# A change to a kernel

A Trainium2 kernel in raw Bass. Each change is traced through the code before it is run; then its result is given, and at the end why.

## The inputs

From the reference program:

~~~python
kernel_name = 'mk_cond_seq_d1_seqx_r2_d9c5c8'
~~~

The reference program's inputs, by name, type and shape:

~~~text
x: float32 [2, 2048, 512]
cond_1024: float32 [2, 512]
L0_cond_Wc: float32 [512, 3072]
L0_cond_bc: float32 [3072]
L0_cond_Wq: float32 [512, 512]
L0_cond_bq: float32 [512]
L0_cond_Wk: float32 [512, 512]
L0_cond_bk: float32 [512]
L0_cond_Wv: float32 [512, 512]
L0_cond_bv: float32 [512]
L0_cond_Wo: float32 [512, 512]
L0_cond_bo: float32 [512]
L0_cond_W1: float32 [512, 2048]
L0_cond_b1: float32 [2048]
L0_cond_W2: float32 [2048, 512]
L0_cond_b2: float32 [512]
~~~

## The kernel

This version passes the check below. Parts that the changes do not touch are left out, as marked.

~~~python
import concourse.bass as bass
from concourse import mybir
from contextlib import ExitStack
F32 = mybir.dt.float32
F32R = mybir.dt.float32r
ALU = mybir.AluOpType
ACT = mybir.ActivationFunctionType
AX = mybir.AxisListType
P = 128
B, S, H = 2, 2048, 512
NH = 16
DH = H // NH
MLP = 4 * H
EPS = 1e-5
KT = H // P
HPG = P // DH
G = NH // HPG
TOK = 512
TT = TOK // P
NBLK = B * S // TOK
BPB = S // TOK
NKT = S // P
MT = MLP // P
ROW_BC, ROW_BQ, ROW_BK, ROW_BV, ROW_B1, ROW_C = 0, 6 * KT, 7 * KT, 8 * KT, 9 * KT, 9 * KT + MT
ROWS = ROW_C + B * KT
SCALE_MSA, SHIFT_MSA, SCALE_MLP, SHIFT_MLP = 0, KT, 2 * KT, 3 * KT
G_MSA, GBO, G_MLP, GB2 = range(4)
class Space:
    def __init__(self, nc, ctx, name):
        self.parts = ctx.enter_context(nc.sbuf_tensor(f"{name}_parts", [P, KT, TOK], F32R))
        size = KT * TOK * 4
        self.plain = nc.alloc_sbuf_tensor_at(f"{name}_plain", [P, KT, TOK], F32, offset=nc.sbuf_base - size)
class Shared:
    def __init__(self, nc, ctx):
        def sb(name, shape):
            return ctx.enter_context(nc.sbuf_tensor(name, shape, F32))
# ... lines 37 to 43 left out
        self.q_parts = nc.dram_tensor("q_parts", [B * G, P, 2, S], F32, kind="Internal").ap()
        self.k_parts = nc.dram_tensor("k_parts", [B * G, P, 2, S], F32, kind="Internal").ap()
        self.v_rows = nc.dram_tensor("v_rows", [B * S, H], F32, kind="Internal").ap()
        self.inv_rows = nc.dram_tensor("inv_rows", [HPG, TOK], F32, kind="Internal").ap()
        self.y_cols = nc.dram_tensor("y_cols", [B * G, P, S], F32, kind="Internal").ap()
class Late:
    def __init__(self, nc, ctx):
        self.space = [Space(nc, ctx, f"late{n}") for n in range(3)]
        self.wo = ctx.enter_context(nc.sbuf_tensor("wo", [P, KT, H], F32))
def load_stacked(sp, dst, src, parts, group, tok, done):
    for r, part in enumerate(parts):
        sp.dma_start(dst[r * DH:(r + 1) * DH, :, :].bitcast(F32),
                     src[bass.ds(group, 1), :, part, tok:tok + TOK].rearrange("a (h c) n -> c (a h) n", c=DH)).then_inc(done, 16)
def project(nc, sh, x, c, Wc, bc, Wq, bq, Wk, bk, Wv, bv, b1, bo, b2):
    with ExitStack() as ctx:
        def sb(name, shape, dt=F32):
            return ctx.enter_context(nc.sbuf_tensor(name, shape, dt))
        def pb(name, shape):
            return ctx.enter_context(nc.psum_tensor(name, shape, F32))
        def sem(name):
            return ctx.enter_context(nc.semaphore(name))
# ... lines 65 to 108 left out
        PER_BLOCK = 2 * G + TT
        N_QK = 2 * G
        PARTS = (0, 1, 3, 4, 2, 5)
        RESULTS = (0, 1, 2, 3, 4, 6, 8)
        ROWS_AT = ((0, 2), (1, 3), (2, 4), (3, 5))
        RESULT_AT = ((1, 2, 0), (2, 3, 0), (3, 4, 0), (4, 4, 1), (5, 5, 0), (6, 5, 1))
# ... lines 115 to 121 left out
            def load_wc(e):
                sp.dma_start(wc[:, e % 2, :, :], wc_parts[PARTS[e]]).then_inc(wc_in[e], 16)
# ... lines 124 to 179 left out
            def root(k):
                pool.wait_ge(stats_ready, k + 1)
                pool.tensor_tensor(rstd[:, :], var_eps[:, :], neg_half[:, :], ALU.pow).then_inc(rstd_ready, 1)
# ... lines 183 to 190 left out
            def after(ins):
                steps[0] += 1
                ins.then_inc(dve, 1)
                v.wait_ge(dve, steps[0])
# ... lines 195 to 211 left out
            def split_xm(k, q):
                v.wait_ge(mm_done, PER_BLOCK * (k - 1) + 1) if not isinstance(k, int) or k > 1 else None
                for t in range(KT):
                    v.wait_ge(t_taken, 2 + KT * k + t + 1)
                    v.tensor_copy(xm_hi[:, q, t, :], xm[:, t % 2, :]).then_inc(hi_step, 1)
                    v.wait_ge(hi_step, KT * k + t + 1)
                    v.tensor_tensor(xm_lo[:, q, t, :], xm[:, t % 2, :], xm_hi[:, q, t, :].bitcast(F32),
                                    ALU.subtract).then_inc(xm_split, 1)
            def split_qk(k, ms):
                for m in ms:
                    v.wait_ge(mm_taken, 4 + PER_BLOCK * k + m + 1)
                    v.wait_ge(qk_stored[m % 4], 16 * (k * N_QK // 4 + m // 4) + 1)
                    v.tensor_copy(qk_out[:, m % 4, 0, :], qk[:, m % 2, :]).then_inc(qk_hi_step, 1)
                    v.wait_ge(qk_hi_step, N_QK * k + m + 1)
                    v.tensor_tensor(qk_out[:, m % 4, 1, :], qk[:, m % 2, :], qk_out[:, m % 4, 0, :].bitcast(F32),
                                    ALU.subtract).then_inc(qk_split, 1)
# ... lines 228 to 236 left out
            def mod_columns(e, column, one):
                v.wait_ge(g_done, RESULTS[e] + 1)
                part = PARTS[e]
                for b in range(B):
                    last = v.tensor_tensor(sh.mod[:, b, column:column + KT], g_bank[:, :].rearrange("p (t b) -> p b t", t=H // 2)[:, b, 0:KT],
                                           sh.vecs[:, ROW_BC + part * KT:ROW_BC + (part + 1) * KT], ALU.add)
                if one:
                    after(last)
                    last = v.tensor_scalar(sh.mod[:, :, column:column + KT], sh.mod[:, :, column:column + KT], 1.0, None, ALU.add)
                last.then_inc(g_taken, 1)
            def gate(e, b):
                wide, gate, bias = ((0, G_MSA, GBO), (1, G_MLP, GB2))[e - 4]
                v.wait_ge(wide_in, 16 * 4)
                v.wait_ge(g_done, RESULTS[e] + b + 1)
                after(v.tensor_tensor(sh.gates[:, b, gate, :], g_bank[:, :], bc_wide[:, wide, :], ALU.add))
                v.tensor_tensor(sh.gates[:, b, bias, :], sh.gates[:, b, gate, :], bc_wide[:, 2 + wide, :], ALU.mult).then_inc(g_taken, 1)
            def result(e, b):
                if e == 2:
                    mod_columns(e, SHIFT_MLP, False)
                elif e == 3:
                    mod_columns(e, SCALE_MLP, True)
                else:
                    gate(e, b)
            def high_w(n):
                v.wait_ge(w_in[n], 16)
                return v.tensor_copy(w_hi[:, n, :, :], w_raw[n])
            mod_columns(0, SHIFT_MSA, False)
            high_w(0).then_inc(w_hi_ready, 1)
            mod_columns(1, SCALE_MSA, True)
            split_xm(0, 0)
            for n in (1, 2):
                after(high_w(n))
                v.tensor_tensor(w_lo[:, n, :, :], w_raw[n], w_hi[:, n, :, :].bitcast(F32), ALU.subtract).then_inc(w_split[n], 1)
            def body(k, i, q, has_next):
                if has_next:
                    norm(k + 1, i + q, 1 - q)
                split_qk(k, range(N_QK // 2))
                if has_next:
                    split_xm(k + 1, 1 - q)
                split_qk(k, range(N_QK // 2, N_QK))
            with v.Fori(0, NBLK // 2 - 1) as i:
                for q in range(2):
                    body(2 * i + q, i, q, True)
            body(NBLK - 2, NBLK // 2 - 1, 0, True)
            for m in range(N_QK):
                split_qk(NBLK - 1, (m,))
                for at, e, b in RESULT_AT:
                    if at == m:
                        result(e, b)
        @block.scalar
        def _(act):
            act.wait_ge(vecs_ready, 1)
            act.wait_ge(const_ready, 5)
            act.activation(c_silu[:, :, 0:B], sh.vecs[:, ROW_C:ROWS].rearrange("p (b s) -> p s b", s=KT), ACT.Silu).then_inc(silu_ready, 1)
            def take_rows(e):
                act.wait_ge(c_done, e + 1)
                if e >= 2:
                    act.wait_ge(g_done, RESULTS[e - 1])
                act.activation(c_part[:, e % 2, :], c_bank[:, :], ACT.Copy).then_inc(c_taken, 1)
            def modulate(k, b, t0=0):
                for t in range(KT):
                    act.wait_ge(t_done, KT * k + t + 1)
                    act.wait_ge(xm_split, KT * k + t + 1)
                    act.activation(xm[:, t % 2, :], t_bank[t % 2][:, :], ACT.Identity,
                                   scale=sh.mod[:, bass.ds(b, 1), SCALE_MSA + t].rearrange("p a -> p (a)"),
                                   bias=sh.mod[:, bass.ds(b, 1), SHIFT_MSA + t].rearrange("p a -> p (a)")).then_inc(t_taken, 1)
            def take_qk(k, ms):
                for m in ms:
                    act.wait_ge(mm_done, 1 + PER_BLOCK * k + m + 1)
                    act.wait_ge(qk_split, N_QK * k + m + 1)
                    g = m // 2
                    if m % 2 == 0:
                        ins = act.activation(qk[:, 0, :], mm_bank[m % 4][:, :], ACT.Identity,
                                             scale=1.0 / DH, bias=sh.bq_scaled[:, g:g + 1])
                    else:
                        ins = act.activation(qk[:, 1, :], mm_bank[m % 4][:, :], ACT.Identity,
                                             bias=sh.vecs[:, ROW_BK + g:ROW_BK + g + 1])
                    ins.then_inc(mm_taken, 1)
            def body(k, next_b, has_next):
                if not has_next:
                    for m in range(N_QK // 2):
                        take_qk(k, (m,))
                        for at, e in ROWS_AT:
                            if at == m:
                                take_rows(e)
                else:
                    take_qk(k, range(N_QK // 2))
                if has_next:
                    modulate(k + 1, next_b)
                take_qk(k, range(N_QK // 2, N_QK))
                for t in range(TT):
                    act.wait_ge(mm_done, 1 + PER_BLOCK * k + N_QK + t + 1)
                    act.wait_ge(v_stored[t % 2], 16 * (k * TT // 2 + t // 2) + 1)
                    act.activation(v_out[:, t % 2, :], mm_bank[(N_QK + t) % 4][:, :], ACT.Copy).then_inc(mm_taken, 1)
            take_rows(0)
            take_rows(1)
            act.wait_ge(g_taken, 2)
            modulate(0, 0)
            with act.Fori(0, NBLK // 2 - 1) as i:
                for q in range(2):
                    body(2 * i + q, (2 * i + q + 1) // BPB, True)
            body(NBLK - 2, B - 1, True)
            body(NBLK - 1, 0, False)
        @block.tensor
        def _(pe):
            pe.wait_ge(rows_in, 16 * 6)
            pe.wait_ge(const_ready, 5)
            pe.transpose(c_bank[:, 0:ROWS], rows[:, :], sh.ident[0:ROWS, 0:ROWS]).then_inc(rows_t, 1)
            def part_rows(e):
                pe.wait_ge(wc_in[e], 16)
                if e:
                    pe.wait_ge(c_taken, e)
                for s in range(KT):
                    last = pe.matmul(c_bank[s * P // KT:(s + 1) * P // KT, :], c_silu[:, s, :], wc[:, e % 2, s, :], start=True, stop=True)
                last.then_inc(c_done, 1)
            def part_columns(e):
                pe.wait_ge(c_taken, e + 1)
                if e:
                    pe.wait_ge(g_taken, RESULTS[e])
                for t in range(KT):
                    last = pe.matmul(g_bank[:, t * B:(t + 1) * B], c_part[:, e % 2, t * P:(t + 1) * P], select[:, :], start=True, stop=True)
                last.then_inc(g_done, 1)
            def part_wide(e, b):
                pe.wait_ge(c_taken, e + 1)
                pe.wait_ge(g_taken, RESULTS[e] + b)
                pe.matmul(g_bank[:, :], select_wide[:, b, :], c_part[:, e % 2, :], start=True, stop=True).then_inc(g_done, 1)
            def transposes(k, q):
                pe.wait_ge(xn_ready, k + 1)
                for t in range(KT):
                    pe.wait_ge(t_taken, KT * k + t + 1)
                    for s in range(TT):
                        last = pe.transpose(t_bank[t % 2][:, s * P:(s + 1) * P], xb[:, q, s, t * P:(t + 1) * P], sh.ident[:, :])
                    last.then_inc(t_done, 1)
            def three(bank, hi_l, lo_l, hi_r, lo_r):
                for t in range(KT):
                    pe.matmul(bank, hi_l(t), hi_r(t), start=(t == 0), stop=False)
                    pe.matmul(bank, hi_l(t), lo_r(t), start=False, stop=False)
                    last = pe.matmul(bank, lo_l(t), hi_r(t), start=False, stop=(t == KT - 1))
                last.then_inc(mm_done, 1)
            def products(k, q, ms):
                for m in ms:
                    pe.wait_ge(mm_taken, PER_BLOCK * k + m + 1)
                    pe.wait_ge(w_split[m % 2 if m < N_QK else 2], 1)
                    bank = mm_bank[m % 4][:, :]
                    if m < N_QK:
                        n, g = m % 2, m // 2
                        three(bank, lambda t: w_hi[:, n, t, g * P:(g + 1) * P], lambda t: w_lo[:, n, t, g * P:(g + 1) * P],
                              lambda t: xm_hi[:, q, t, :], lambda t: xm_lo[:, q, t, :])
                    else:
                        s = m - N_QK
                        three(bank, lambda t: xm_hi[:, q, t, s * P:(s + 1) * P], lambda t: xm_lo[:, q, t, s * P:(s + 1) * P],
                              lambda t: w_hi[:, 2, t, :], lambda t: w_lo[:, 2, t, :])
            def body(k, q, has_next):
                pe.wait_ge(xm_split, 2 + KT * (k + 1))
                products(k, q, range(N_QK // 2))
                if has_next:
                    transposes(k + 1, 1 - q)
                products(k, q, range(N_QK // 2, PER_BLOCK))
            pe.wait_ge(silu_ready, 1)
            part_rows(0)
            pe.wait_ge(select_ready, 1)
            part_columns(0)
            part_rows(1)
            part_columns(1)
            transposes(0, 0)
            with pe.Fori(0, NBLK // 2 - 1) as i:
                for q in range(2):
                    body(2 * i + q, q, True)
            body(NBLK - 2, 0, True)
            pe.wait_ge(xm_split, 2 + KT * NBLK)
            for m in range(PER_BLOCK):
                products(NBLK - 1, 1, (m,))
                for at, e in ROWS_AT:
                    if at == m:
                        part_rows(e)
                for at, e, b in RESULT_AT:
                    if at == m:
                        part_columns(e) if e < 4 else part_wide(e, b)
STACK = 3 * DH
Q_PARTS, K_PARTS = (0, 0, 1), (0, 1, 0)
N_IT = B * G * BPB
N_MAX = BPB * HPG * TT
CHUNK = TOK // P
N_PAIR = NKT // 2
def attend(nc, sh, late, x, Wo, W1):
    with ExitStack() as ctx:
        def sb(name, shape, dt=F32):
            return ctx.enter_context(nc.sbuf_tensor(name, shape, dt))
        def pb(name, shape):
            return ctx.enter_context(nc.psum_tensor(name, shape, F32))
        def sem(name):
            return ctx.enter_context(nc.semaphore(name))
        km_space, qm_space = [*sh.space[1:3], *late.space[0:2]], [sh.space[0], late.space[2]]
        km = [t.parts for t in km_space]
        ks = sb("ks", [STACK + 1, HPG, S], F32R)
        qm = [t.parts for t in qm_space]
        qs = [sb(f"qs{u}", [STACK + 1, HPG, TOK], F32R) for u in range(2)]
        vs = sb("vs", [P, NKT, P])
        probs = sb("probs", [P, 4, HPG, TOK])
        pair_sum = sb("pair_sum", [P, 2, 2, HPG, TOK])
        part_max = sb("part_max", [P, 2, HPG * TT, BPB])
        neg_max = sb("neg_max", [P, HPG * TT])
        neg_max_row = sb("neg_max_row", [HPG * TT, P], F32R)
        y_raw = sb("y_raw", [P, 2, TOK])
        d_raw, inv = sb("d_raw", [P, TOK]), sb("inv", [P, TOK])
        d_small, inv_small = sb("d_small", [P, HPG * TOK // P]), sb("inv_small", [P, HPG * TOK // P])
        y_out = sb("y_out", [P, 2, TOK])
        s_bank = [pb(f"s_bank{n}", [P, TOK]) for n in range(3)]
        y_bank = pb("y_bank", [P, TOK])
        d_bank = pb("d_bank", [P, TOK])
        m_bank = [pb(f"m_bank{n}", [P, TOK]) for n in range(3)]
        km_in = [sem(f"km_in{c}") for c in range(BPB)]
        ks_in = [sem(f"ks_in{c}") for c in range(BPB)]
        v_in = [sem(f"v_in{c}") for c in range(BPB)]
        qm_in = [sem(f"qm_in{u}") for u in range(2)]
        qs_in = [sem(f"qs_in{u}") for u in range(2)]
        row_in = [sem(f"row_in{u}") for u in range(2)]
        ones_row = sem("ones_row")
        s_done, p_done, av_done, pair_ready, d_done = sem("s_done"), sem("p_done"), sem("av_done"), sem("pair_ready"), sem("d_done")
        quad_low, quad_high, pair_low = sem("quad_low"), sem("quad_high"), sem("pair_low")
        y_taken, d_taken, y_normed, inv_ready = sem("y_taken"), sem("d_taken"), sem("y_normed"), sem("inv_ready")
        d_moved, small_ready, inv_stored, inv_in = sem("d_moved"), sem("small_ready"), sem("inv_stored"), sem("inv_in")
        y_stored = [sem(f"y_stored{u}") for u in range(2)]
        m_done, m_taken, neg_ready = sem("m_done"), sem("m_taken"), sem("neg_ready")
        wo_in, next_in = sem("wo_in"), sem("next_in")
        LEAD = 12
        N_QUAD, N_SC = N_PAIR // 2, HPG * NKT
        M_USES = N_MAX + 1
        BEFORE = 2
        def place(i, n):
            return n + (1 if n >= BEFORE or (isinstance(i, int) and i == 0) else 0)
        def place_transposed(i):
            return 0 if isinstance(i, int) and i == N_IT - 1 else BEFORE
        def max_done(i, n):
            return M_USES * i + place(i, n)
        def transposed_done(i):
            return M_USES * (i + 1) + place_transposed(i)
        TAKEN = 3
        def before(at):
            return 2 if at < 2 else 3
        block = ctx.enter_context(nc.Block())
        @block.sync
        def _(sp):
            def load_km(group, c):
                load_stacked(sp, km[c], sh.k_parts, K_PARTS, group, c * TOK, km_in[c])
            def load_ks(group, c):
                load_stacked(sp, ks[:, :, c * TOK:(c + 1) * TOK], sh.k_parts, K_PARTS, group, c * TOK, ks_in[c])
            def load_v(group, c):
                row, col = sp.snap(group // G * S + c * TOK), sp.snap(group % G * P)
                sp.dma_start(vs[:, c * CHUNK:(c + 1) * CHUNK, :],
                             sh.v_rows[bass.ds(row, TOK), bass.ds(col, P)].rearrange("(t p) n -> p t n", p=P)).then_inc(v_in[c], 16)
            def load_qm(group, qt):
                u = qt % 2
                load_stacked(sp, qm[u], sh.q_parts, Q_PARTS, group, qt * TOK, qm_in[u])
            def load_qs(group, qt):
                u = qt % 2
                load_stacked(sp, qs[u], sh.q_parts, Q_PARTS, group, qt * TOK, qs_in[u])
            def load_row(u):
                sp.dma_start(qs[u][STACK:STACK + 1, :, :].rearrange("a h n -> a (h n)").bitcast(F32),
                             neg_max_row[:, :].bitcast(F32)).then_inc(row_in[u], 16)
            def iteration(group, qt, last_group):
                i = BPB * group + qt
                following = [(group + (qt + d) // BPB, (qt + d) % BPB) for d in (1, 2)]
                there = [not (last_group and qt + d >= BPB) for d in (1, 2)]
                if there[1]:
                    sp.wait_ge(m_done, max_done(i, N_MAX - 1))
                    load_qm(*following[1])
                if there[0]:
                    sp.wait_ge(s_done, 1 + N_SC * i)
                    load_qs(*following[0])
                for c in range(BPB - 1 if qt == BPB - 1 else BPB):
                    if qt == BPB - 2 and not last_group:
                        sp.wait_ge(m_done, max_done(i + 1, HPG * TT * (c + 1) - 1))
                        load_km(group + 1, c)
                    if qt == BPB - 1 and not last_group:
                        sp.wait_ge(s_done, 1 + N_SC * i + HPG * CHUNK * (c + 1))
                        load_ks(group + 1, c)
                        sp.wait_ge(av_done, 4 + NKT * i + CHUNK * (c + 1))
                        load_v(group + 1, c)
                if there[0]:
                    sp.wait_ge(m_taken, TAKEN + transposed_done(i + 1))
                    load_row((qt + 1) % 2)
                if qt == BPB - 1 and not last_group:
                    c = BPB - 1
                    sp.wait_ge(s_done, 1 + N_SC * (i + 1))
                    load_ks(group + 1, c)
                    sp.wait_ge(av_done, 4 + NKT * (i + 1))
                    load_v(group + 1, c)
            for c in (2, 3):
                load_km(0, c)
            load_qm(0, 1)
            load_qs(0, 0)
            for c in range(BPB):
                load_ks(0, c)
                load_v(0, c)
            sp.dma_start(late.wo[:, :, :], Wo.rearrange("(t p) n -> p t n", p=P)).then_inc(wo_in, 16)
            sp.wait_ge(m_taken, TAKEN + transposed_done(0))
            load_row(0)
            with sp.Fori(0, B * G - 1) as group:
                for qt in range(BPB):
                    iteration(group, qt, False)
            for qt in range(BPB - 1):
                iteration(B * G - 1, qt, True)
            sp.wait_ge(m_done, max_done(N_IT - 1, N_MAX - 1))
            for c in range(BPB):
                cols = slice(c * MLP // 4, (c + 1) * MLP // 4)
                sp.dma_start(km_space[c].plain[:, :, :], W1[:, cols].rearrange("(t p) n -> p t n", p=P)).then_inc(next_in, 16)
            sp.wait_ge(y_stored[0], 1 + 16 * ((G - 1) * BPB // 2 + 1))
            sp.dma_start(qm_space[0].plain[:, :, :], sh.y_cols[0:G, :, 0:TOK].rearrange("g p n -> p g n")).then_inc(next_in, 16)
            sp.dma_start(qm_space[1].plain[:, :, :], x[0, 0:TOK, :].rearrange("(t p) d -> p t d", p=P)).then_inc(next_in, 16)
            iteration(B * G - 1, BPB - 1, True)
            sp.wait_ge(next_in, 16 * (BPB + 2))
            sp.wait_ge(wo_in, 16)
            for u in range(2):
                sp.wait_ge(y_stored[u], 1 + 16 * N_IT // 2)
        @block.gpsimd
        def _(pool):
            for s, n in ((s_done, 1), (p_done, 2), (av_done, 4), (pair_ready, 2), (d_done, 2), (y_taken, 1),
                         (d_taken, 1), (y_normed, 2), (m_taken, TAKEN), (d_moved, 1), (inv_stored, 1), (inv_in, 1),
                         (y_stored[0], 1), (y_stored[1], 1)):
                pool.sem_inc(s, n)
            for s in (km_in[0], km_in[1], qm_in[0]):
                pool.sem_inc(s, 16 * 3)
            pool.memset(ks[STACK:STACK + 1, :, :].bitcast(F32), 1.0).then_inc(ones_row, 1)
            def body(i, last):
                for j in range(N_PAIR):
                    q, half = j // 2, j % 2
                    if half == 0:
                        pool.wait_ge(d_done, N_QUAD * i + q + 1)
                    for r in (1,) if last else (0, 1):
                        pool.wait_ge(p_done, 2 + N_SC * i + HPG * (2 * j + 1) + 2 * r + 2)
                        ins = pool.tensor_tensor(pair_sum[:, q % 2, half, 2 * r:2 * r + 2, :], probs[:, 2 * j % 4, 2 * r:2 * r + 2, :],
                                                 probs[:, (2 * j + 1) % 4, 2 * r:2 * r + 2, :], ALU.add)
                    ins.then_inc(pair_ready, 1)
                    if half == 1:
                        pool.wait_ge(pair_ready, 2 + N_PAIR * i + j + 1)
                        pool.tensor_tensor(pair_sum[:, q % 2, 0, 2:4, :], pair_sum[:, q % 2, 0, 2:4, :],
                                           pair_sum[:, q % 2, 1, 2:4, :], ALU.add).then_inc(quad_high, 1)
            with pool.Fori(0, N_IT - 1) as i:
                body(i, False)
            body(N_IT - 1, True)
        @block.scalar
        def _(act):
            def take_y(i, u):
                act.wait_ge(av_done, 4 + NKT * (i + 1))
                act.wait_ge(y_normed, i + 1)
                act.activation(y_raw[:, u, :], y_bank[:, :], ACT.Copy).then_inc(y_taken, 1)
            def take_sums(i):
                act.wait_ge(d_done, 2 + N_QUAD * (i + 1))
                act.wait_ge(d_moved, 16 * i + 1)
                act.activation(d_raw[:, :], d_bank[:, :], ACT.Copy).then_inc(d_taken, 1)
            def move_sums(i):
                act.wait_ge(d_taken, 1 + i + 1)
                act.dma_start(d_small[:, :], d_raw[0:P:DH, :]).then_inc(d_moved, 16)
            def store_inv(i):
                act.wait_ge(small_ready, i + 1)
                act.wait_ge(inv_in, 16 * i + 1)
                act.dma_start(sh.inv_rows, inv_small[:, :]).then_inc(inv_stored, 16)
            def load_inv(i):
                act.wait_ge(inv_stored, 16 * (i + 1) + 1)
                act.wait_ge(y_normed, 2 + i)
                act.dma_start(inv[:, :], sh.inv_rows.rearrange("h (a n) -> h a n", a=1).broadcast_to([HPG, DH, TOK])).then_inc(inv_in, 16)
            def store_y(i, u):
                group, tok = act.snap(i // BPB), act.snap(i % BPB * TOK)
                act.wait_ge(y_normed, 2 + i + 1)
                act.dma_start(sh.y_cols[bass.ds(group, 1), :, bass.ds(tok, TOK)].rearrange("a p n -> p (a n)"),
                              y_out[:, u, :]).then_inc(y_stored[u], 16)
            def body(i, u, has_prev, last=False):
                for t in range(NKT):
                    for h in range(HPG):
                        act.wait_ge(s_done, 1 + N_SC * i + HPG * t + h + 1)
                        if h == 0:
                            act.wait_ge(av_done, NKT * i + t + 1)
                            act.wait_ge(pair_ready, N_PAIR * i + t // 2 + 1)
                            if last and t >= 4:
                                act.wait_ge(pair_low, t // 2 - 1)
                        act.activation(probs[:, t % 4, h, :], s_bank[(HPG * t + h) % 3][:, :], ACT.Exp).then_inc(p_done, 1)
                    if t == 0 and has_prev:
                        take_y(i - 1, 1 - u)
                    if t == 4 and has_prev:
                        take_sums(i - 1)
                    if t == 5 and has_prev:
                        move_sums(i - 1)
                    if t == 8 and has_prev:
                        store_inv(i - 1)
                    if t == 10 and has_prev:
                        load_inv(i - 1)
                    if t == 14 and has_prev:
                        store_y(i - 1, 1 - u)
            body(0, 0, False)
            with act.Fori(0, N_IT // 2 - 2) as j:
                body(2 * j + 1, 1, True)
                body(2 * j + 2, 0, True)
            for i in range(N_IT - 3, N_IT):
                body(i, i % 2, True, i == N_IT - 1)
            take_y(N_IT - 1, 1)
            take_sums(N_IT - 1)
            store_y(N_IT - 1, 1)
        @block.vector
        def _(v):
            def maximum(i, u, n):
                c, hs = n // (HPG * TT), n % (HPG * TT)
                v.wait_ge(m_done, max_done(i, n))
                v.tensor_reduce(part_max[:, u, hs, c:c + 1], m_bank[place(i, n) % 3][:, :], AX.X, ALU.max).then_inc(m_taken, 1)
            def negative(i, u):
                v.wait_ge(m_taken, TAKEN + max_done(i, N_MAX - 1))
                v.tensor_reduce(neg_max[:, :], part_max[:, u, :, :], AX.X, ALU.max, negate=True).then_inc(neg_ready, 1)
            def as_row(i, row_before=None):
                v.wait_ge(m_done, transposed_done(i))
                if row_before is not None:
                    v.wait_ge(*row_before)
                v.tensor_copy(neg_max_row[:, :], m_bank[place_transposed(i) % 3][0:HPG * TT, 0:P]).then_inc(m_taken, 1)
            def quad(i, q):
                v.wait_ge(pair_ready, 2 + N_PAIR * i + 2 * q + 2)
                v.tensor_tensor(pair_sum[:, q % 2, 0, 0:2, :], pair_sum[:, q % 2, 0, 0:2, :],
                                pair_sum[:, q % 2, 1, 0:2, :], ALU.add).then_inc(quad_low, 1)
            QUAD_AT, INVERT_AT, NORMALISE_AT = (44, 60, 10, 28), 40, 62
            QUARTER = TOK // 4
            def invert_small(i):
                v.wait_ge(d_moved, 16 * (i + 1) + 1)
                v.wait_ge(inv_stored, 16 * i + 1)
                v.reciprocal(inv_small[:, :], d_small[:, :]).then_inc(small_ready, 1)
            def invert_last(n):
                if n == 0:
                    v.wait_ge(d_taken, 1 + N_IT)
                s = slice(n * QUARTER, (n + 1) * QUARTER)
                v.reciprocal(inv[:, s], d_raw[:, s]).then_inc(inv_ready, 1)
            def normalise(i, u, inv_there):
                v.wait_ge(y_taken, 1 + i + 1)
                v.wait_ge(y_stored[u], 16 * (i // 2) + 1)
                v.wait_ge(*inv_there)
                v.tensor_tensor(y_out[:, u, :], y_raw[:, u, :], inv[:, :], ALU.mult).then_inc(y_normed, 1)
            def body(i, u, has_prev, ahead):
                after = {(1, QUAD_AT[0]): [lambda: quad(i, 0)], (1, QUAD_AT[1]): [lambda: quad(i, 1)], (2, QUAD_AT[2]): [lambda: quad(i, 2)]}
                if has_prev:
                    after[1, QUAD_AT[3]] = [lambda: quad(i - 1, 3)]
                    after[1, INVERT_AT] = [lambda: invert_small(i - 1)]
                    after[1, NORMALISE_AT] = [lambda: normalise(i - 1, 1 - u, (inv_in, 16 * i + 1))]
                def step(d, n):
                    if d <= ahead:
                        maximum(i + d, (u + d) % 2, n)
                    for work in after.get((d, n), ()):
                        work()
                for n in range(LEAD, N_MAX):
                    step(1, n)
                if ahead >= 1:
                    negative(i + 1, 1 - u)
                if ahead >= 2:
                    for n in range(BEFORE):
                        step(2, n)
                if ahead >= 1:
                    as_row(i + 1, (row_in[u], 16 * (i // 2 + 1)))
                for n in range(BEFORE if ahead >= 2 else 0, LEAD):
                    step(2, n)
            for n in range(N_MAX):
                maximum(0, 0, n)
            negative(0, 0)
            for n in range(BEFORE):
                maximum(1, 1, n)
            as_row(0)
            for n in range(BEFORE, LEAD):
                maximum(1, 1, n)
            body(0, 0, False, 2)
            with v.Fori(0, N_IT // 2 - 2) as j:
                body(2 * j + 1, 1, True, 2)
                body(2 * j + 2, 0, True, 2)
            for i in range(N_IT - 3, N_IT - 1):
                body(i, i % 2, True, N_IT - 1 - i)
            def last_pair(j):
                q, half = j // 2, j % 2
                v.wait_ge(p_done, 2 + N_SC * (N_IT - 1) + HPG * (2 * j + 1) + 2)
                v.wait_ge(d_done, N_QUAD * (N_IT - 1) + q + 1)
                v.tensor_tensor(pair_sum[:, q % 2, half, 0:2, :], probs[:, 2 * j % 4, 0:2, :], probs[:, (2 * j + 1) % 4, 0:2, :],
                                ALU.add).then_inc(pair_low, 1)
            def last_quad(q):
                for j in (2 * q, 2 * q + 1):
                    last_pair(j)
                v.wait_ge(pair_low, 2 * q + 2)
                quad(N_IT - 1, q)
            quad(N_IT - 2, 3)
            last_quad(0)
            invert_small(N_IT - 2)
            last_quad(1)
            last_quad(2)
            normalise(N_IT - 2, 0, (inv_in, 16 * (N_IT - 1) + 1))
            last_quad(3)
            for n in range(4):
                invert_last(n)
            normalise(N_IT - 1, 1, (inv_ready, 4))
        @block.tensor
        def _(pe):
            def max_product(i, u, n):
                c, h, s = n // (HPG * TT), n // TT % HPG, n % TT
                if n == 0:
                    pe.wait_ge(qm_in[u], 16 * 3 * (i // 2 + 1))
                if n % (HPG * TT) == 0:
                    pe.wait_ge(km_in[c], 16 * 3 * (i // BPB + 1))
                pe.wait_ge(m_taken, TAKEN + max_done(i, n) - before(place(i, n)))
                pe.matmul(m_bank[place(i, n) % 3][:, :], qm[u][0:STACK, h, s * P:(s + 1) * P], km[c][0:STACK, h, :],
                          start=True, stop=True).then_inc(m_done, 1)
            def max_transpose(i):
                pe.wait_ge(neg_ready, i + 1)
                pe.wait_ge(m_taken, TAKEN + transposed_done(i) - before(place_transposed(i)))
                pe.transpose(m_bank[place_transposed(i) % 3][0:HPG * TT, 0:P], neg_max[:, :], sh.ident[:, :]).then_inc(m_done, 1)
            def scores(i, u, t, h):
                if h == 0 and t % CHUNK == 0:
                    pe.wait_ge(ks_in[t // CHUNK], 16 * 3 * (i // BPB + 1))
                n = HPG * t + h
                pe.wait_ge(p_done, 2 + N_SC * i + n + 1 - (1 if n == 0 else 3))
                pe.matmul(s_bank[n % 3][:, :], ks[:, h, t * P:(t + 1) * P], qs[u][:, h, :], start=True, stop=True).then_inc(s_done, 1)
            def times_v(i, t):
                if t % CHUNK == 0:
                    pe.wait_ge(v_in[t // CHUNK], 16 * (i // BPB + 1))
                if t == 0:
                    pe.wait_ge(y_taken, i + 1)
                pe.wait_ge(p_done, 2 + N_SC * i + HPG * (t + 1))
                for h in range(HPG):
                    last = pe.matmul(y_bank[h * DH:(h + 1) * DH, :], vs[:, t, h * DH:(h + 1) * DH], probs[:, t % 4, h, :],
                                     start=(t == 0), stop=(t == NKT - 1))
                last.then_inc(av_done, 1)
            def sums(i, q):
                if q == 0:
                    pe.wait_ge(d_taken, i + 1)
                pe.wait_ge(quad_low, N_QUAD * i + q + 1)
                pe.wait_ge(quad_high, N_QUAD * i + q + 1)
                for h in range(HPG):
                    last = pe.matmul(d_bank[h * DH:(h + 1) * DH, :], sh.ones[:, 0:DH], pair_sum[:, q % 2, 0, h, :],
                                     start=(q == 0), stop=(q == N_QUAD - 1))
                last.then_inc(d_done, 1)
            LATE = 2
            def body(i, u, has_prev, ahead):
                pe.wait_ge(qs_in[u], 16 * 3 * (i // 2 + 1))
                pe.wait_ge(row_in[u], 16 * (i // 2 + 1))
                left = []
                if ahead >= 1:
                    left = [lambda n=n: max_product(i + 1, 1 - u, n) for n in range(LEAD, N_MAX)]
                if ahead >= 2:
                    left += [lambda n=n: max_product(i + 2, u, n) for n in range(BEFORE)]
                if ahead >= 1:
                    left += [lambda: None] * (BEFORE if ahead == 1 else 0) + [lambda: max_transpose(i + 1)]
                if ahead >= 2:
                    left += [lambda n=n: max_product(i + 2, u, n) for n in range(BEFORE, LEAD)]
                def some_more(n):
                    for step in left[:n]:
                        step()
                    del left[:n]
                for t in range(NKT):
                    for h in range(HPG):
                        scores(i, u, t, h)
                        some_more(1)
                    if t > 0:
                        times_v(i, t - 1)
                    elif has_prev:
                        times_v(i - 1, NKT - 1)
                    if t % 4 == 0:
                        q = t // 4 - LATE
                        if q >= 0:
                            sums(i, q)
                        elif has_prev:
                            sums(i - 1, N_QUAD + q)
                some_more(len(left))
            for n in range(N_MAX):
                max_product(0, 0, n)
            for n in range(BEFORE):
                max_product(1, 1, n)
            max_transpose(0)
            for n in range(BEFORE, LEAD):
                max_product(1, 1, n)
            pe.wait_ge(ones_row, 1)
            body(0, 0, False, 2)
            with pe.Fori(0, N_IT // 2 - 2) as j:
                body(2 * j + 1, 1, True, 2)
                body(2 * j + 2, 0, True, 2)
            for i in range(N_IT - 3, N_IT):
                body(i, i % 2, True, min(2, N_IT - 1 - i))
            times_v(N_IT - 1, NKT - 1)
            for q in range(N_QUAD - LATE, N_QUAD):
                sums(N_IT - 1, q)
def feed_forward(nc, sh, late, x, W2, out):
    with ExitStack() as ctx:
        def sb(name, shape, dt=F32):
            return ctx.enter_context(nc.sbuf_tensor(name, shape, dt))
        def pb(name, shape):
            return ctx.enter_context(nc.psum_tensor(name, shape, F32))
        def sem(name):
            return ctx.enter_context(nc.semaphore(name))
        w1_raw = [t.plain for t in (*sh.space[1:3], *late.space[0:2])]
        w2_raw = sb("w2_raw", [P, MT, H])
        w1_hi, w1_lo = sb("w1_hi", [P, 2, KT, P], F32R), sb("w1_lo", [P, 2, KT, P], F32R)
        w2_hi, w2_lo = sb("w2_hi", [P, 2, H], F32R), sb("w2_lo", [P, 2, H], F32R)
        wo_hi, wo_lo = sb("wo_hi", [P, KT, H], F32R), sb("wo_lo", [P, KT, H], F32R)
        yb = sh.space[0].plain
        y_hi, y_lo = sb("y_hi", [P, KT, TOK], F32R), sb("y_lo", [P, KT, TOK], F32R)
        xb = [late.space[2].plain, sb("xb2", [P, TT, H])]
        stats, mv = sb("stats2", [P, TT, 6]), sb("mv2", [P, TT, 2])
        var_eps, rstd, neg_half = sb("var_eps2", [P, TT]), sb("rstd2", [P, TT]), sb("neg_half2", [P, TT])
        xn = late.wo
        xm = sb("xm2", [P, KT, TOK])
        xm_hi, xm_lo = sb("xm2_hi", [P, KT, TOK], F32R), sb("xm2_lo", [P, KT, TOK], F32R)
        h = sb("h", [P, 2, TOK])
        h_hi, h_lo = sb("h_hi", [P, 2, TOK], F32R), sb("h_lo", [P, 2, TOK], F32R)
        gated = sb("gated", [P, TT, H])
        acc_bank = [pb(f"acc_bank{t}", [P, H]) for t in range(TT)]
        up_bank = [pb(f"up_bank{n}", [P, TOK]) for n in range(2)]
        o_bank = pb("o_bank", [P, H])
        t_bank = pb("t_bank", [P, TOK])
        w2_in = [sem(f"w2_in{c}") for c in range(4)]
        y_in = [sem(f"y_in{g}") for g in range(G)]
        first_o, first_t = acc_bank, [up_bank[0], t_bank, o_bank, up_bank[1]]
        x_in = [sem(f"x2_in{q}") for q in range(2)]
        stored = [sem(f"stored{q}") for q in range(2)]
        wo_hi_ready, wo_split, half_ready = sem("wo_hi_ready"), sem("wo_split"), sem("half_ready")
        y_biased, y_split, y_hi_step = sem("y_biased"), sem("y_split"), sem("y_hi_step")
        x_biased, wo_done, wo_taken, gated_step, x1_step = sem("x_biased"), sem("wo_done"), sem("wo_taken"), sem("gated_step"), sem("x1_step")
        norm_step, stats_seen, stats_ready, rstd_ready, xn_ready, x1_biased = (
            sem("norm_step2"), sem("stats_seen2"), sem("stats_ready2"), sem("rstd_ready2"), sem("xn_ready2"), sem("x1_biased"))
        t_done, t_taken, xm_hi_step, xm_split = sem("t_done2"), sem("t_taken2"), sem("xm_hi_step"), sem("xm_split2")
# ... lines 854 to 859 left out
        def gate(b, which):
            return sh.gates[:, bass.ds(b, 1), which, :].rearrange("p a n -> p (a n)")
        @block.sync
        def _(sp):
            def load_y(k):
                group, tok = sp.snap(k // BPB * G), sp.snap(k % BPB * TOK)
                for g in range(G):
                    sp.dma_start(yb[:, g, :], sh.y_cols[bass.ds(group + g, 1), :, bass.ds(tok, TOK)].rearrange("a p n -> p (a n)")).then_inc(y_in[g], 16)
# ... lines 868 to 873 left out
            def body(k, i, q, load_next):
                if load_next:
                    sp.wait_ge(y_split, KT * (k + 2))
                    load_y(k + 2)
                for t in range(TT):
                    sp.wait_ge(out_ready, TT * k + t + 1)
                    sp.dma_start(out_blocks[k, t], xb[q][:, t, :]).then_inc(stored[q], 16)
                if load_next:
                    sp.wait_ge(stored[q], 16 * TT * (i + 1))
                    sp.dma_start(xb[q][:, :, :], x_blocks[k + 2]).then_inc(x_in[q], 16)
# ... lines 884 to 899 left out
            def bias_x(i, q, b, t):
                if t == 0:
                    pool.wait_ge(x_in[q], 16 * (i + 1))
                pool.tensor_tensor(xb[q][:, t, :], xb[q][:, t, :], gate(b, GBO), ALU.add).then_inc(x_biased, 1)
            def root(k):
                pool.wait_ge(stats_ready, k + 1)
                pool.tensor_tensor(rstd[:, :], var_eps[:, :], neg_half[:, :], ALU.pow).then_inc(rstd_ready, 1)
            def bias_x1(k, q, b, t):
                if t == 0:
                    pool.wait_ge(xn_ready, k + 1)
                pool.tensor_tensor(xb[q][:, t, :], xb[q][:, t, :], gate(b, GB2), ALU.add).then_inc(x1_biased, 1)
            def split_w1(n, j):
                pool.wait_ge(w1_hi_ready, n + 1)
                pool.tensor_tensor(w1_lo[:, j % 2, :, :], w1_raw[j * 4 // MT][:, :, j % (MT // 4) * P:(j % (MT // 4) + 1) * P], w1_hi[:, j % 2, :, :].bitcast(F32),
                                   ALU.subtract).then_inc(w1_split, 1)
            def split_w2(n, j):
                pool.wait_ge(w2_hi_ready, n + 1)
                pool.tensor_tensor(w2_lo[:, j % 2, :], w2_raw[:, j, :], w2_hi[:, j % 2, :].bitcast(F32), ALU.subtract).then_inc(w2_split, 1)
# ... lines 918 to 948 left out
            def split_y(k, gs=range(G)):
                v.wait_ge(wo_done, TT * k + 1)
                for g in gs:
                    v.wait_ge(y_biased, G * k + g + 1)
                    v.tensor_copy(y_hi[:, g, :], yb[:, g, :]).then_inc(y_hi_step, 1)
                    v.wait_ge(y_hi_step, G * k + g + 1)
                    v.tensor_tensor(y_lo[:, g, :], yb[:, g, :], y_hi[:, g, :].bitcast(F32), ALU.subtract).then_inc(y_split, 1)
            def residual(k, q, b, t, bank=o_bank):
                n = TT * k + t
                v.wait_ge(wo_done, 1 + n + 1)
                v.tensor_tensor(gated[:, t, :], bank[:, :], gate(b, G_MSA), ALU.mult).then_inc(wo_taken, 1)
                v.wait_ge(wo_taken, 1 + n + 1)
                v.wait_ge(x_biased, n + 1)
                v.tensor_tensor(xb[q][:, t, :], xb[q][:, t, :], gated[:, t, :], ALU.add).then_inc(x1_step, 1)
                v.wait_ge(x1_step, n + 1)
                v.bn_stats(stats[:, t, :], xb[q][:, t, :]).then_inc(norm_step, 1)
            def variance(k):
                v.wait_ge(norm_step, (TT + 1) * k + TT)
                v.sem_inc(stats_seen, 1)
                for t in range(TT):
                    last = v.bn_aggr(mv[:, t, :], stats[:, t, :])
                last.then_inc(norm_step, 1)
                v.wait_ge(norm_step, (TT + 1) * (k + 1))
                v.tensor_scalar(var_eps[:, :], mv[:, :, 1], EPS, None, ALU.add).then_inc(stats_ready, 1)
            def normalise(k, q):
                v.wait_ge(rstd_ready, k + 1)
                for t in range(TT):
                    last = v.tensor_scalar(xn[:, t, :], xb[q][:, t, :], mv[:, t, 0:1], rstd[:, t:t + 1], ALU.subtract, ALU.mult)
                last.then_inc(xn_ready, 1)
            def split_xm(k):
                v.wait_ge(up_done, MT * k + 2)
                for t in range(KT):
                    v.wait_ge(t_taken, 1 + KT * k + t + 1)
                    v.tensor_copy(xm_hi[:, t, :], xm[:, t, :]).then_inc(xm_hi_step, 1)
                    v.wait_ge(xm_hi_step, KT * k + t + 1)
                    v.tensor_tensor(xm_lo[:, t, :], xm[:, t, :], xm_hi[:, t, :].bitcast(F32), ALU.subtract).then_inc(xm_split, 1)
            def high_w1(n, j):
                v.wait_ge(up_done, n + 1)
                v.tensor_copy(w1_hi[:, j % 2, :, :], w1_raw[j * 4 // MT][:, :, j % (MT // 4) * P:(j % (MT // 4) + 1) * P]).then_inc(w1_hi_ready, 1)
            def high_w2(n, j):
                v.wait_ge(w2_in[j * 4 // MT], 16)
                v.wait_ge(down_done, n + 1)
                v.tensor_copy(w2_hi[:, j % 2, :], w2_raw[:, j, :]).then_inc(w2_hi_ready, 1)
            def split_h(n, j):
                v.wait_ge(up_taken, 2 + n + 1)
                v.wait_ge(down_done, n + 1)
                v.tensor_copy(h_hi[:, j % 2, :], h[:, j % 2, :]).then_inc(h_hi_step, 1)
                v.wait_ge(h_hi_step, n + 1)
                v.tensor_tensor(h_lo[:, j % 2, :], h[:, j % 2, :], h_hi[:, j % 2, :].bitcast(F32), ALU.subtract).then_inc(h_split, 1)
            def result_gated(k, b):
                v.wait_ge(down_done, 2 + MT * (k + 1))
                for t in range(TT):
                    v.tensor_tensor(gated[:, t, :], acc_bank[t][:, :], gate(b, G_MLP), ALU.mult).then_inc(acc_taken, 1)
            def result(k, q):
                v.wait_ge(x1_biased, TT * (k + 1))
                v.wait_ge(acc_taken, 4 + TT * (k + 1))
                for t in range(TT):
                    v.tensor_tensor(xb[q][:, t, :], xb[q][:, t, :], gated[:, t, :], ALU.add).then_inc(out_ready, 1)
            def parts_for(k, j, more_w1=True, more_w2=True):
                n = MT * k + j
                split_h(n, j)
                if more_w1:
                    high_w1(n + 2, (j + 2) % MT)
                if more_w2:
                    high_w2(n + 1, (j + 1) % MT)
# ... lines 1014 to 1051 left out
            def bias_y(k):
                for g in range(G):
                    act.wait_ge(y_in[g], 16 * (k + 1))
                    act.activation(yb[:, g, :], yb[:, g, :], ACT.Identity, bias=sh.vecs[:, ROW_BV + g:ROW_BV + g + 1]).then_inc(y_biased, 1)
            def modulate(k, b, t, bank=t_bank):
                act.wait_ge(t_done, KT * k + t + 1)
                act.wait_ge(xm_split, KT * k + t + 1)
                act.activation(xm[:, t, :], bank[:, :], ACT.Identity,
                               scale=sh.mod[:, bass.ds(b, 1), SCALE_MLP + t].rearrange("p a -> p (a)"),
                               bias=sh.mod[:, bass.ds(b, 1), SHIFT_MLP + t].rearrange("p a -> p (a)")).then_inc(t_taken, 1)
            def gelu(n, j):
                act.wait_ge(up_done, 2 + n + 1)
                act.wait_ge(h_split, n + 1)
                act.activation(h[:, j % 2, :], up_bank[j % 2][:, :], ACT.Gelu, bias=sh.vecs[:, ROW_B1 + j:ROW_B1 + j + 1]).then_inc(up_taken, 1)
            def body(k, next_b, has_next):
                for j in range(MT):
                    gelu(MT * k + j, j)
                    if has_next and j == 0:
                        bias_y(k + 1)
                    if has_next and 10 <= j < 10 + KT:
                        modulate(k + 1, next_b, j - 10)
# ... lines 1073 to 1082 left out
            def three(bank, first, last, hi_l, lo_l, hi_r, lo_r):
                pe.matmul(bank, hi_l, hi_r, start=first, stop=False)
                pe.matmul(bank, hi_l, lo_r, start=False, stop=False)
                return pe.matmul(bank, lo_l, hi_r, start=False, stop=last)
            def project_out(k, t, bank=None):
                if bank is None:
                    bank = o_bank
                    pe.wait_ge(wo_taken, TT * k + t + 1)
                s = slice(t * P, (t + 1) * P)
                for g in range(G):
                    if t == 0:
                        pe.wait_ge(y_split, G * k + g + 1)
                    last = three(bank[:, :], g == 0, g == G - 1, y_hi[:, g, s], y_lo[:, g, s], wo_hi[:, g, :], wo_lo[:, g, :])
                last.then_inc(wo_done, 1)
            def transposes(k, t, bank=None):
                if t == 0:
                    pe.wait_ge(xn_ready, k + 1)
                if bank is None:
                    bank = t_bank
                    pe.wait_ge(t_taken, KT * k + t + 1)
                for s in range(TT):
                    last = pe.transpose(bank[:, s * P:(s + 1) * P], xn[:, s, t * P:(t + 1) * P], sh.ident[:, :])
                last.then_inc(t_done, 1)
            def up(k, j):
                n = MT * k + j
                pe.wait_ge(w1_split, n + 1)
                pe.wait_ge(up_taken, n + 1)
                for t in range(KT):
                    if j == 0:
                        pe.wait_ge(xm_split, 4 + KT * k + t + 1)
                    last = three(up_bank[j % 2][:, :], t == 0, t == KT - 1, w1_hi[:, j % 2, t, :], w1_lo[:, j % 2, t, :],
                                 xm_hi[:, t, :], xm_lo[:, t, :])
                last.then_inc(up_done, 1)
            def down(k, j):
                n = MT * k + j
                pe.wait_ge(w2_split, n + 1)
                pe.wait_ge(h_split, 2 + n + 1)
                for t in range(TT):
                    if j == 0:
                        pe.wait_ge(acc_taken, TT * k + t + 1)
                    s = slice(t * P, (t + 1) * P)
                    last = three(acc_bank[t][:, :], j == 0, j == MT - 1, h_hi[:, j % 2, s], h_lo[:, j % 2, s],
                                 w2_hi[:, j % 2, :], w2_lo[:, j % 2, :])
                last.then_inc(down_done, 1)
            def body(k, has_next):
                for j in range(MT):
                    up(k, j)
                    if j:
                        down(k, j - 1)
                    if has_next and 3 <= j < 3 + TT:
                        project_out(k + 1, j - 3)
                    if has_next and 10 <= j < 10 + KT:
                        transposes(k + 1, j - 10)
                down(k, MT - 1)
# ... lines 1137 to 1146 left out
def program(nc, x, cond, Wc, bc, Wq, bq, Wk, bk, Wv, bv, Wo, bo, W1, b1, W2, b2, out):
    with ExitStack() as ctx:
        sh = Shared(nc, ctx)
        project(nc, sh, x, cond, Wc, bc, Wq, bq, Wk, bk, Wv, bv, b1, bo, b2)
        late = Late(nc, ctx)
        attend(nc, sh, late, x, Wo, W1)
        feed_forward(nc, sh, late, x, W2, out)
_INS = ["x", "cond_1024"] + ["L0_cond_" + n for n in "Wc bc Wq bq Wk bk Wv bv Wo bo W1 b1 W2 b2".split()]
def kernel(**inputs):
# ... lines 1156 to 1160 left out
    for name in _INS:
        a = np.ascontiguousarray(inputs[name])
        arrays[f"in_{name}"] = a
        args.append(nc.dram_tensor(f"in_{name}", a.shape, mybir.dt.from_np(a.dtype), kind="ExternalInput").ap())
    out = nc.dram_tensor("out", (B, S, H), F32, kind="ExternalOutput").ap()
# ... lines 1166 to 1169 left out
~~~

## The check

Each version is built for the chip and then run in the instruction-level simulator with its race detector on. The run must end, and the outputs must be finite and agree with the reference within bounds. A version can fail by a data race, a semaphore race, a deadlock, NaN or inf, wrong values, a read of memory that it has not written, or a refusal by the build. The simulator fills memory that was never written with NaN and refuses most reads of bytes that still belong to an earlier tile.

## Change 1, to the kernel above

~~~diff
--- before.py
+++ after.py
@@ -650,7 +650,7 @@
                 v.wait_ge(pair_ready, 2 + N_PAIR * i + 2 * q + 2)
                 v.tensor_tensor(pair_sum[:, q % 2, 0, 0:2, :], pair_sum[:, q % 2, 0, 0:2, :],
                                 pair_sum[:, q % 2, 1, 0:2, :], ALU.add).then_inc(quad_low, 1)
-            QUAD_AT, INVERT_AT, NORMALISE_AT = (44, 60, 10, 28), 40, 62
+            QUAD_AT, INVERT_AT, NORMALISE_AT = (44, 60, 10, 28), 44, 62
             QUARTER = TOK // 4
             def invert_small(i):
                 v.wait_ge(d_moved, 16 * (i + 1) + 1)
~~~

### Trace

1. The diff has one hunk, in `attend`, vector engine. `INVERT_AT` goes from 40 to 44, while `QUAD_AT` stays (44, 60, 10, 28) and `NORMALISE_AT` stays 62. Places touched: the dict `after` in the vector `body`, the issue slot of `invert_small(i - 1)` (`d_small`, `inv_small`, semaphores `d_moved`, `inv_stored`, `small_ready`), and whatever else sits under key (1, 44).

2. Constants: DH = 512/16 = 32, HPG = 4, TT = 4, BPB = 4, NKT = 16. So N_MAX = 64, N_SC = 64, N_PAIR = 8, N_QUAD = 4, M_USES = 65, LEAD = 12, BEFORE = 2.

3. Does the later `invert_small` itself stay ordered? It waits `d_moved >= 16 * (i + 1) + 1` and `inv_stored >= 16 * i + 1`. Both waits travel with the function, so moving it four steps leaves its reads and writes ordered. In body 1, `move_sums(0)` follows `take_sums(0)`, which needs sums(0, 3). The PE issues that at t = 4, after score index 19, when n = 31 has been issued. `quad(0, 3)` at step 28 precedes it, so this path can proceed.

4. What does key (1, 44) hold? The dict starts with `(1, QUAD_AT[0]): [lambda: quad(i, 0)]`, that is key (1, 44). With `has_prev`, the line `after[1, INVERT_AT] = [lambda: invert_small(i - 1)]` is now an assignment to that same key (1, 44). It replaces the list and does not append. Hence `quad(i, 0)` is never emitted in any body with a predecessor. In body 0, `has_prev` is False, so `quad(0, 0)` survives.

5. Count of `quad_low`, which starts at 0. Body 0 issues quad(0, 0) at (1, 44), quad(0, 1) at (1, 60) and quad(0, 2) at (2, 10), reaching 3. Body 1 (j = 0, i = 1) issues quad(0, 3) at step 28, reaching 4. At step 44 it issues only invert_small(0). The next increment is quad(1, 1) at step 60, which would make 5.

6. The consumer is `sums(1, 0)`: `pe.wait_ge(quad_low, N_QUAD * i + q + 1)` = 5. In the PE body it comes at t = 8, since q = 8 // 4 - 2 = 0. Could quad(1, 1) meet that wait in place of the missing quad, giving wrong numbers instead of a stop? Before the sums at t = 8, the PE has run scores 0 to 35 (9 × 4 = 36), each followed by `some_more(1)`. `left` begins with max_product(2, 12), so the last one issued is n = 12 + 35 = 47.

7. The vector engine must reach step 60 for quad(1, 1). Its `maximum(2, 48)` waits `m_done >= max_done(2, 48)` = 65·2 + 49 = 179. With n = 47 finished, `m_done` stands at 130 + 48 = 178. max_product(2, 48) lies behind sums(1, 0) in the PE program, and that wait is unmet. The vector queue is strict FIFO, so the later quad cannot pass it.

8. The cycle is therefore: PE at sums(1, 0) wants `quad_low` 5, which needs quad(1, 1). That sits behind maximum(2, 48), which needs max_product(2, 48), which sits behind sums(1, 0). Is there another incrementer of `quad_low`? Only `quad` carries `.then_inc(quad_low, 1)`; the gpsimd preset list does not name it. Nothing breaks the cycle.

9. Could a race appear before the stop? With the PE blocked, no `sums` reads the unsummed half. Pool pairs of q = 0 for i = 1 wait `d_done >= 5`; d_done becomes 2 + 4 = 6 once sums(0, 3) ends, so they are written after sums(0, 2), the previous reader of slot 0. Pool's q = 1 waits for 6, also covered. For q = 2 it wants `d_done` 7, which never comes. Step 3 covers the invert chain. No unordered access turns up.

10. The other keys: (1, 60), (2, 10), (1, 28) and (1, 62) remain distinct, so only `quad(i, 0)` is lost. `last_quad(0)` in the tail is issued explicitly, but it lies far beyond the stop.

11. Weighing: the lost instruction is a certainty of how the Python dict is filled, and the stall at iteration i = 1 holds on every schedule because both queues reach fixed waits. Wrong values would need sums(1, 0) to pass, which step 7 excludes. The forecast is a deadlock among PE and vector, with the other engines then starving.

Verdict before the run: it deadlocks (chance of passing: 2 in 100).

### Result

The version deadlocked.

~~~text
DeadlockException: Deadlock detected!
simulate(): machine quiescent with 6 timeline(s) still parked — deadlock:
  Core 0: DVE waits for PE, PE waits for DVE.
  The program has branches, so an instruction said to be still to come may never run.
  Core 0: DVE is stuck at I-4805 (TensorReduce, kernel.py:640): m_done (Sem184) is 178 and must be >= 179. PE I-6144 (Matmult, kernel.py:735) adds 1 on each pass of its loop, and PE is stuck in that loop at I-6511; 247 more instructions would add to it.
  Core 0: PE is stuck at I-6511 (EventSemaphore, just before kernel.py:763): quad_low (Sem171) is 4 and must be >= 5. DVE I-4712 (TensorTensor, kernel.py:651) adds 1 on each pass of its loop, and DVE is stuck in that loop at I-4805; 16 more instructions would add to it.
  Core 0: SP is stuck at I-2474 (DMACopy, kernel.py:495): m_taken (Sem185) is 181 and must be >= 200. DVE I-4642 (TensorReduce, kernel.py:640) adds 1 on each pass of its loop, and DVE is stuck in that loop at I-4805; 247 more instructions would add to it.
  Core 0: PL is stuck at I-2780 (RegisterAlu, just before kernel.py:568): d_done (Sem170) is 6 and must be >= 7. PE I-6185 (Matmult, kernel.py:763) adds 1 on each pass of its loop, and PE is stuck in that loop at I-6511; 21 more instructions would add to it.
  Core 0: ACT is stuck at I-3244 (RegisterAlu, just before kernel.py:613): s_done (Sem166) is 101 and must be >= 102. PE I-6136 (Matmult, kernel.py:746) adds 1 on each pass of its loop, and PE is stuck in that loop at I-6511; 319 more instructions would add to it.
~~~

## Trying a fix

Step 4 found the fault: the assignment at key (1, 44) drops `quad(1, 0)`. The message's `quad_low` 4 against 5 is step 6's wait, and `m_done` 178 against 179 is step 7's. Key (1, `INVERT_AT`) must hold both calls, so the entry has to be extended, with 44 kept.

~~~diff
--- before.py
+++ after.py
@@ -671,5 +671,5 @@
                 if has_prev:
                     after[1, QUAD_AT[3]] = [lambda: quad(i - 1, 3)]
-                    after[1, INVERT_AT] = [lambda: invert_small(i - 1)]
+                    after.setdefault((1, INVERT_AT), []).append(lambda: invert_small(i - 1))
                     after[1, NORMALISE_AT] = [lambda: normalise(i - 1, 1 - u, (inv_in, 16 * i + 1))]
                 def step(d, n):
~~~

Each body again issues `quad(i, 0)` at step 44, so `quad_low` reaches 5 for `sums(1, 0)`; `invert_small(i - 1)` follows it. The new risk is the later inversion stalling the vector queue. Its `d_moved` comes from ACT at t = 5, while step 44 needs the product after score 32, at t = 8, so no cycle forms. The remaining keys stay distinct, and both functions keep their waits. Chance of passing: 96 in 100.

The patched version passed the check.

The run confirms that holding both calls under key (1, 44) clears the deadlock and brings no race or wrong value; the patched version was not run on a chip. The patch cures the fault: `quad(i, 0)` is emitted again and 44 stays. It gives up no part of the change; at step 44 the inversion merely queues behind the quad. A free key such as 45 would also separate them, untested.

## Why change 1 failed

The deciding rule comes from the code: a Python dict assignment replaces the list under an equal key. Before the change the inversion had 40, a key of its own, and that alone protected the quad.

The cycle consists of real semaphore waits on in-order streams, which the Trainium skill ("TensorE: Matmul & The Clock Gate") gives for VectorE and for matmuls, so a chip would hang too (not run).

The trace in hindsight. The forecast was right. Step 4 decided it by finding the overwritten key, and steps 6 to 8 closed the cycle. The message also shows Pool held at `d_done` 6 against 7, as step 9 foresaw. The result settles step 6's question whether the run could slip through to wrong values: it stops first. Step 9's finding of no earlier race fits, since the run reached the deadlock with none reported. The patched version passed with 44 kept, so the later slot itself was harmless, as step 3 held. No step rested on left-out lines.

To carry over. When a change moves a slot constant that serves as a dict key for scheduled work, compare it with every other key in that dict: an equal key assigned later silently drops the earlier work and its semaphore increment. Then follow the consumer of that increment to see whether a later increment can reach it.
